# A change to a kernel

A Trainium2 kernel in raw Bass. Each change is traced through the code before it is run; then its result is given, and at the end why.

## The inputs

From the reference program:

~~~python
kernel_name = 'mk_seq_preln_d1_jaxref_r4_826e3a'
_drawn_inputs = setup_inputs
def setup_inputs(seed: int=0):
    np.random.seed(seed)
    _w = jnp.asarray
    def _L0_attn_setup():
        import jax, jax.numpy as jnp
        import numpy as np
        import math
        B, N, E, D = (4, 2048, 256, 64)
        key = jax.random.key(seed)
        kx, kq, kk, kv, ko = jax.random.split(key, 5)
        x = jax.random.normal(kx, (B, N, E), dtype=jnp.float32)
        wq = jnp.sign(jax.random.normal(kq, (D, E), dtype=jnp.float32)) / math.sqrt(E)
        wk = jnp.sign(jax.random.normal(kk, (D, E), dtype=jnp.float32)) / math.sqrt(E)
        wv = jnp.sign(jax.random.normal(kv, (D, E), dtype=jnp.float32)) / math.sqrt(E)
        wo = jnp.sign(jax.random.normal(ko, (E, D), dtype=jnp.float32)) / math.sqrt(D)
        return {'x': x, 'wq': wq, 'wk': wk, 'wv': wv, 'wo': wo}
    _L0_attn_in = _L0_attn_setup()
    def _L0_ffn_setup():
        import jax, jax.numpy as jnp
        import numpy as np
        import math
        BETA = 0.9
        THRESHOLD = 1.0
        NUM_STEPS = 5
        ALPHA = 2.0
        @jax.custom_vjp
        def spike_fn(u):
            return (u > 0).astype(u.dtype)
        def _spike_fwd(u):
            return (spike_fn(u), u)
        def _spike_bwd(u, g):
            s = jnp.pi / 2.0 * ALPHA * u
            return (g * (ALPHA / 2.0) / (1.0 + s * s),)
        spike_fn.defvjp(_spike_fwd, _spike_bwd)
        key = jax.random.key(seed)
        k1, k2, k3 = jax.random.split(key, 3)
        n_embd = 256
        x = jax.random.normal(k1, (4, 512, n_embd), dtype=jnp.float32)
        W_fc = jax.random.normal(k2, (4 * n_embd, n_embd), dtype=jnp.float32) / math.sqrt(n_embd)
        W_proj = jax.random.normal(k3, (n_embd, 4 * n_embd), dtype=jnp.float32) / math.sqrt(4 * n_embd)
        return {'x': x, 'W_fc': W_fc, 'W_proj': W_proj}
    _L0_ffn_in = _L0_ffn_setup()
    _d = {'L0_attn_x': _L0_attn_in['x'], 'L0_attn_wq': _L0_attn_in['wq'], 'L0_attn_wk': _L0_attn_in['wk'], 'L0_attn_wv': _L0_attn_in['wv'], 'L0_attn_wo': _L0_attn_in['wo'], 'L0_ffn_W_fc': _L0_ffn_in['W_fc'], 'L0_ffn_W_proj': _L0_ffn_in['W_proj']}
    _x0 = _d['L0_attn_x']
    _d['L0_attn_x'] = jax.random.normal(jax.random.fold_in(jax.random.key(seed), 1), (8, 1024, 256), dtype=_x0.dtype)
    del _x0
    return _d
def setup_inputs(seed=0):
    import zlib
    import numpy as np
    out = dict(_drawn_inputs(seed))
    spreads = {}
    factors = {}
    for name, (base, spread) in spreads.items():
        noise = np.random.default_rng([zlib.crc32(name.encode()), seed]).standard_normal(out[name].shape)
        drawn = base * np.exp(spread * noise) if base else spread * noise
        out[name] = jnp.asarray(drawn.astype(out[name].dtype))
    for name, factor in factors.items():
        out[name] = (out[name] * factor).astype(out[name].dtype)
    return out
~~~

## The kernel

This version passes the check below. Parts that the changes do not touch are left out, as marked.

~~~python
import concourse.bass as bass
from concourse import mybir
from contextlib import ExitStack
import math
import numpy as np
BATCHES, SEQ, EMB, HEAD, HID = 8, 1024, 256, 64, 1024
P = 128
GROUP = 512
TILES = GROUP // P
GROUPS = BATCHES * SEQ // GROUP
PER_BATCH = SEQ // GROUP
EC = EMB // P
FC = HID // P
GE = TILES * EMB
RING = 4
EPS = 1e-5
ATT_SCALE = math.sqrt(3.0 / HEAD)
BETA, THRESHOLD, NUM_STEPS = 0.9, 1.0, 5
UNROLL = 4
FIRST = 1
LOOPS = (GROUPS - 3 - FIRST) // UNROLL
LAST = FIRST + UNROLL * LOOPS
def spike_counts(y):
    y, one = np.float32(y), np.float32(1.0)
    mem, count = np.float32(0.0), 0
    for _ in range(NUM_STEPS):
        reset = one if mem > np.float32(THRESHOLD) else np.float32(0.0)
        mem = np.float32(np.float32(np.float32(BETA) * mem) + y) - reset * np.float32(THRESHOLD)
        count += int(mem > np.float32(THRESHOLD))
    return count
def spike_thresholds():
    found = []
    for n in range(1, NUM_STEPS + 1):
        low, high = (int(np.float32(v).view(np.int32)) for v in (0.01, 4.0))
        while high - low > 1:
            mid = (low + high) // 2
            if spike_counts(np.int32(mid).view(np.float32)) >= n:
                high = mid
            else:
                low = mid
        found.append(float(np.int32(low).view(np.float32)))
    return found
def build(nc, x, w_kv, w_qq, w_o, w_up, w_down, out):
    f32, f32r = mybir.dt.float32, mybir.dt.float32r
    ACT, ALU = mybir.ActivationFunctionType, mybir.AluOpType
    THETA = spike_thresholds()
# ... lines 47 to 49 left out
    with ExitStack() as ctx:
        def sb(name, shape, dt=f32):
            return ctx.enter_context(nc.sbuf_tensor(name, shape, dt))
        def bank(name):
            return ctx.enter_context(nc.psum_tensor(name, [P, 512], f32))
        def sem(name):
            return ctx.enter_context(nc.semaphore(name))
        wkv_raw = sb("wkv_raw", [P, EC * 2 * HEAD])
        wqq_raw = sb("wqq_raw", [P, EC * 2 * HEAD])
        wo2 = sb("wo2", [P, EMB])
        wkv_h, wkv_l = (sb(f"wkv_{s}", [P, EC, 2 * HEAD], f32r) for s in "hl")
        wqq_h, wqq_l = (sb(f"wqq_{s}", [P, EC, 2 * HEAD], f32r) for s in "hl")
        wup_h, wup_l = (sb(f"wup_{s}", [P, EC, HID], f32r) for s in "hl")
        wdn_h, wdn_l = (sb(f"wdn_{s}", [P, FC, EMB], f32r) for s in "hl")
        ident = sb("ident", [P, P])
        averager = sb("averager", [P, P])
        xs = sb("xs", [P, RING, GE])
        x1 = sb("x1", [P, RING, GE])
        x2n = sb("x2n", [P, GE])
        xT_h, xT_l = (sb(f"xT_{s}", [P, 2, EC, GROUP], f32r) for s in "hl")
        x2T_h, x2T_l = (sb(f"x2T_{s}", [P, 2, EC, GROUP], f32r) for s in "hl")
        qT = sb("qT", [P, 2, GROUP], f32r)
        kvT = sb("kvT", [P, GROUP])
        kv_scaled = sb("kv_scaled", [P, GROUP])
        x_block = sb("x_block", [P, EC * GROUP])
        kv = sb("kv", [P, TILES, 2, 2, HEAD], f32r)
        energy_half = sb("energy_half", [P, HEAD])
        energy = sb("energy", [P, 2, HEAD])
        eo_h, eo_l = (sb(f"eo_{s}", [P, EMB], f32r) for s in "hl")
        relu = sb("relu", [P, 2, GROUP])
        hid = sb("hid", [P, 4, GROUP])
        hid_h, hid_l = (sb(f"hid_{s}", [P, 2, FC, GROUP], f32r) for s in "hl")
        wup_raw = hid[:, :, :].rearrange("p s n -> p (s n)")
        wdn_raw = x1[:, 2:4, :].rearrange("p s n -> p (s n)")
# ... lines 84 to 96 left out
        def by_matmul(r, n):
            return isinstance(r, int) and n < 3
        def turn_banks(n):
            return (work_ps, hid_ps, y_ps)[n]
        def x_turned(r, n, k):
            if by_matmul(r, n):
                return turn_banks(n)[k][:, :]
            return x2n[:, k * GROUP:(k + 1) * GROUP]
        def turn2_banks(r, n):
            return {0: y_ps}.get(n, work_ps) if isinstance(r, int) else work_ps
        def q_bank(r, n):
            return {0: work_ps[1], 2: y_ps[1]}.get(n, work_ps[0]) if isinstance(r, int) else work_ps[0]
        def kv_bank(r, n):
            return {1: y_ps[0]}.get(n, kv_ps) if isinstance(r, int) else kv_ps
        last_banks = work_ps + hid_ps
        first_pair_loaded = sem("first_pair_loaded")
        x_block_loaded = sem("x_block_loaded")
        x_turn, first_x_turn = sem("x_turn"), sem("first_x_turn")
        x_loaded = [sem(f"x_loaded{n}") for n in range(RING)]
        x1_free = [sem(f"x1_free{n}") for n in range(RING)]
        w_loaded = {n: sem(f"w_loaded_{n}") for n in ("kv", "qq", "o", "up", "down")}
        ident_zero, ident_ready, half_ready = sem("ident_zero"), sem("ident_ready"), sem("half_ready")
        averager_ready, mean_done = sem("averager_ready"), sem("mean_done")
        wkv_centred, wqq_centred = sem("wkv_centred"), sem("wqq_centred")
        wkv_high, wkv_ready = sem("wkv_high"), sem("wkv_ready")
        wqq_high, wqq_ready = sem("wqq_high"), sem("wqq_ready")
        wup_high, wup_ready = sem("wup_high"), sem("wup_ready")
        wdn_high, wdn_ready = sem("wdn_high"), sem("wdn_ready")
        stats_done = [sem(f"stats{n}_done") for n in (1, 2)]
        moments_ready = [sem(f"moments{n}_ready") for n in (1, 2)]
        aggregated = [sem(f"moments{n}_aggregated") for n in (1, 2)]
        rstd_ready = [sem(f"rstd{n}_ready") for n in (1, 2)]
        x2n_ready, x2n_turned = sem("x2n_ready"), sem("x2n_turned")
        xT_high, xT_ready = sem("xT_high"), sem("xT_ready")
        x2T_high, x2T_ready = sem("x2T_high"), sem("x2T_ready")
        kvT_done, kvT_ready = sem("kvT_done"), sem("kvT_ready")
        kv_turned, kv_in_scale, kv_high, kv_ready = sem("kv_turned"), sem("kv_in_scale"), sem("kv_high"), sem("kv_ready")
        q_done, q_high, q_ready = sem("q_done"), sem("q_high"), sem("q_ready")
        energy_done, energy_out, energy_ready = sem("energy_done"), sem("energy_out"), sem("energy_ready")
        eo_done, eo_high, eo_ready = sem("eo_done"), sem("eo_high"), sem("eo_ready")
        att_done, x1_ready = sem("att_done"), sem("x1_ready")
        up_done, relu_done, hid_done = sem("up_done"), sem("relu_done"), sem("hid_done")
        hid_high, hid_ready = sem("hid_high"), sem("hid_ready")
        y_done, count_step, out_ready = sem("y_done"), sem("count_step"), sem("out_ready")
        last_y_done, last_step = sem("last_y_done"), sem("last_step")
        y_free = sem("y_free")
        def counted(r, first, per_round):
            assert first > 0 or isinstance(r, int), first
            return r * per_round + first
        def upto(r, n, per=1, plus=0):
            return counted(r, per * n + plus, per * UNROLL)
        def upto_batches(r, n):
            return counted(r, n // PER_BATCH, UNROLL // PER_BATCH)
        def upto_slot(r, n):
            return counted(r, 16 * (n // RING + 1), 16 * UNROLL // RING)
        BLOCK_LOADS = 16 * 4 * EC
        BY_MATMUL = 3
        def steps(eng, step):
            for i in range(0, FIRST):
                step(0, i)
            with eng.Fori(0, LOOPS) as r:
                for j in range(UNROLL):
                    step(r, FIRST + j)
            for i in range(LAST, GROUPS + 1):
                step(0, i)
        def there(r, n):
            return not isinstance(r, int) or 0 <= n < GROUPS
        def is_first(r, i):
            return isinstance(r, int) and i == 0
        def is_last(r, n):
            return isinstance(r, int) and n == GROUPS - 1
        def lane(r, n, which):
            return 1 if isinstance(r, int) and n == 1 else which
        def closes_batch(n):
            return n % PER_BATCH == PER_BATCH - 1
        block = ctx.enter_context(nc.Block())
        @block.sync
        def _(sp):
            def load(r, n):
                if there(r, n - RING):
                    sp.wait_ge(x1_ready, upto(r, n - RING + 1))
                sp.dma_start(xs[:, n % RING, :], x_d[r * UNROLL + n, :, :]).then_inc(x_loaded[n % RING], 16)
            def load_blocks(r, n):
                if not isinstance(r, int) or n > BY_MATMUL:
                    sp.wait_ge(x_turn, upto(r, n - BY_MATMUL))
                for i in range(4):
                    for k in range(EC):
                        dst = x_block[32 * i:32 * (i + 1), k * GROUP:(k + 1) * GROUP]
                        sp.dma_start(dst.rearrange("q (t b e) -> q t b e", t=TILES, b=4), x_blocks[r * UNROLL + n, i, k])\
                            .then_inc(x_block_loaded, 16)
            def store(r, n):
                sp.wait_ge(out_ready, upto(r, n + 1, 2))
                sp.dma_start(out_d[r * UNROLL + n, :, :], x1[:, n % RING, :]).then_inc(x1_free[n % RING], 16)
            def store_last(first, end):
                sp.wait_ge(last_step, end * (NUM_STEPS + 1))
                n, cols = GROUPS - 1, slice(first * EMB, end * EMB)
                sp.dma_start(out_d[n, :, cols], x1[:, n % RING, cols]).then_inc(x1_free[n % RING], 16)
            def step(r, i):
                if there(r, i + RING) and not (isinstance(r, int) and i < 0):
                    load_blocks(r, i + RING)
                if there(r, i + RING + 1):
                    load(r, i + RING + 1)
                if there(r, i - 1):
                    store(r, i - 1)
            sp.dma_start(wkv_raw[:, :], w_kv).then_inc(w_loaded["kv"], 16)
            for pair, loaded in enumerate((first_pair_loaded, x_loaded[0])):
                cols = slice(pair * GE // 2, (pair + 1) * GE // 2)
                sp.dma_start(xs[:, 0, cols], x_d[0, :, cols]).then_inc(loaded, 16)
            sp.dma_start(wqq_raw[:, :], w_qq).then_inc(w_loaded["qq"], 16)
            load(0, 1)
            sp.dma_start(wup_raw, w_up).then_inc(w_loaded["up"], 16)
            sp.dma_start(wdn_raw, w_down).then_inc(w_loaded["down"], 16)
            sp.dma_start(wo2[:, :], w_o).then_inc(w_loaded["o"], 16)
            load(0, 2)
            load(0, 3)
# ... lines 212 to 226 left out
        def _(pool):
# ... lines 228 to 234 left out
            def inverse_deviation(r, n, which):
                pool.wait_ge(moments_ready[which], upto(r, n + 1))
                b = lane(r, n, which)
                power = rstd2[:, :] if which else rstd1[:, n % RING, :]
                nc.gpsimd.tensor_tensor(power, ve[b][:, :], neg_half[:, :], ALU.pow)\
                    .then_inc(rstd_ready[which], 1)
            def low_half_of_weights(out_high, raw, high, low, ready, h):
                pool.wait_ge(out_high, h + 1)
                chunks = slice(h * high.shape[1] // 2, (h + 1) * high.shape[1] // 2)
                nc.gpsimd.tensor_tensor(low[:, chunks, :], raw.rearrange("p (k n) -> p k n", k=low.shape[1])[:, chunks, :],
                                        high[:, chunks, :].bitcast(f32), ALU.subtract).then_inc(ready, 1)
            def x_low_half(r, n):
                for k in range(EC):
                    pool.wait_ge(xT_high, upto(r, n, EC, k + 1))
                    last = nc.gpsimd.tensor_tensor(xT_l[:, n % 2, k, :], x_turned(r, n, k),
                                                   xT_h[:, n % 2, k, :].bitcast(f32), ALU.subtract)
                last.then_inc(xT_ready, 1)
            def low_half(r, i, c):
                pool.wait_ge(hid_high, upto(r, i, FC, c + 1))
                nc.gpsimd.tensor_tensor(hid_l[:, i % 2, c, :], hid[:, c % 4, :], hid_h[:, i % 2, c, :].bitcast(f32),
                                        ALU.subtract).then_inc(hid_ready, 1)
            def step(r, i):
                for c in range(FC):
                    if c == 1 and there(r, i + 3):
                        inverse_deviation(r, 2 if is_first(r, i) else i + 3, 0)
                    if c == 4 and there(r, i + 1):
                        inverse_deviation(r, i + 1, 1)
                    if c == 2 and there(r, i + 3) and not is_first(r, i):
                        x_low_half(r, i + 3)
                    if there(r, i):
                        low_half(r, i, c)
                if is_first(r, i):
                    inverse_deviation(r, 3, 0)
            inverse_deviation(0, 0, 0)
            inverse_deviation(0, 1, 0)
            low_half_of_weights(wup_high, wup_raw, wup_h, wup_l, wup_ready, 0)
            low_half_of_weights(wup_high, wup_raw, wup_h, wup_l, wup_ready, 1)
            low_half_of_weights(wdn_high, wdn_raw, wdn_h, wdn_l, wdn_ready, 0)
            low_half_of_weights(wdn_high, wdn_raw, wdn_h, wdn_l, wdn_ready, 1)
            inverse_deviation(0, 0, 1)
            steps(pool, step)
        @block.scalar
        def _(act):
            def high_half_of_weights(centred, raw, high, out_high):
                act.wait_ge(centred, 1)
                nc.scalar.activation(high[:, :, :], raw, ACT.Copy).then_inc(out_high, 1)
            def half_of_columns(loaded, raw, high, out_high, h):
                act.wait_ge(loaded, 16)
                chunks = slice(h * high.shape[1] // 2, (h + 1) * high.shape[1] // 2)
                nc.scalar.activation(high[:, chunks, :], raw.rearrange("p (k n) -> p k n", k=high.shape[1])[:, chunks, :],
                                     ACT.Copy).then_inc(out_high, 1)
            def rectify(r, i, c):
                act.wait_ge(up_done, upto(r, i, FC, c + 1))
                if there(r, i - 1) or c > 1:
                    act.wait_ge(hid_done, upto(r, i, FC, c - 1))
                nc.scalar.activation(relu[:, c % 2, :], hid_ps[c % 2][:, :], ACT.Relu).then_inc(relu_done, 1)
            def square(r, i, c):
                act.wait_ge(relu_done, upto(r, i, FC, c + 1))
                if there(r, i - 1) or c > 3:
                    act.wait_ge(hid_ready, upto(r, i, FC, c - 3))
                nc.scalar.activation(hid[:, c % 4, :], relu[:, c % 2, :], ACT.Square).then_inc(hid_done, 1)
            def high_half(r, i, c):
                act.wait_ge(hid_done, upto(r, i, FC, c + 1))
                nc.scalar.activation(hid_h[:, i % 2, c, :], hid[:, c % 4, :], ACT.Copy).then_inc(hid_high, 1)
            def kvT_out(r, n):
                act.wait_ge(kvT_done, upto(r, n + 1))
                if there(r, n - 1):
                    act.wait_ge(kv_turned, upto(r, n))
                nc.scalar.activation(kvT[:, :], kv_bank(r, n)[:, :], ACT.Copy).then_inc(kvT_ready, 1)
            def kv_high_half(r, n):
                act.wait_ge(kv_in_scale, upto(r, n + 1))
                if there(r, n - 1):
                    act.wait_ge(energy_done, upto(r, n))
                src = kv_scaled[:, :].rearrange("p (a d) -> p a d", d=HEAD)
                dst = kv[:, :, :, 0, :].rearrange("p t s d -> p (t s) d")
                nc.scalar.activation(dst, src, ACT.Copy).then_inc(kv_high, 1)
            def q_high_half(r, n):
                act.wait_ge(q_done, upto(r, n + 1))
                if there(r, n - 2):
                    act.wait_ge(att_done, upto(r, n - 1))
                nc.scalar.activation(qT[:, n % 2, :], q_bank(r, n)[:, :], ACT.Copy).then_inc(q_high, 1)
            def energy_first_half(r, n):
                act.wait_ge(energy_done, upto(r, n + 1))
                if there(r, n - PER_BATCH):
                    act.wait_ge(energy_ready, upto_batches(r, n - 1))
                nc.scalar.activation(energy_half[:, :], e_ps[:, 0:HEAD], ACT.Copy, scale=ATT_SCALE)\
                    .then_inc(energy_out, 1)
            def eo_high_half(r, n):
                act.wait_ge(eo_done, upto_batches(r, n + 1))
                if there(r, n - 2):
                    act.wait_ge(att_done, upto(r, n - 1))
                nc.scalar.activation(eo_h[:, :], e_ps[:, 0:EMB], ACT.Copy).then_inc(eo_high, 1)
            def xT_high_half(r, n):
                if by_matmul(r, n):
                    act.wait_ge(first_x_turn, n + 1)
                else:
                    act.wait_ge(x_turn, upto(r, n + 1 - BY_MATMUL))
                if there(r, n - 2):
                    act.wait_ge(q_done, upto(r, n - 1))
                for k in range(EC):
                    nc.scalar.activation(xT_h[:, n % 2, k, :], x_turned(r, n, k), ACT.Copy).then_inc(xT_high, 1)
            def x2T_high_half(r, n):
                act.wait_ge(x2n_turned, upto(r, n + 1))
                if there(r, n - 2):
                    act.wait_ge(up_done, upto(r, n - 1, FC))
                for k in range(EC):
                    nc.scalar.activation(x2T_h[:, n % 2, k, :], turn2_banks(r, n)[k][:, :], ACT.Copy).then_inc(x2T_high, 1)
            def first_step():
                for c in range(FC):
# ... lines 344 to 361 left out
            def step(r, i):
                if is_first(r, i):
                    first_step()
                    return
                for c in range(FC):
                    if there(r, i):
                        rectify(r, i, c)
                        if c:
                            high_half(r, i, c - 1)
                        square(r, i, c)
                    if c == 0 and there(r, i + 2):
                        q_high_half(r, i + 2)
                    if there(r, i + 2) and closes_batch(i + 2):
                        if c == 1:
                            energy_first_half(r, i + 2)
                        if c == 2:
                            eo_high_half(r, i + 2)
                    if c == 1 and there(r, i + 3):
                        xT_high_half(r, i + 3)
                    if c == 6 and there(r, i + 3):
                        kvT_out(r, i + 3)
                    if c == 6 and there(r, i + 1):
                        x2T_high_half(r, i + 1)
                if there(r, i):
                    high_half(r, i, FC - 1)
                if there(r, i + 3):
                    kv_high_half(r, i + 3)
            high_half_of_weights(wkv_centred, wkv_raw[:, :], wkv_h, wkv_high)
            high_half_of_weights(wqq_centred, wqq_raw[:, :], wqq_h, wqq_high)
            xT_high_half(0, 0)
            xT_high_half(0, 1)
            kvT_out(0, 0)
            kv_high_half(0, 0)
            half_of_columns(w_loaded["up"], wup_raw, wup_h, wup_high, 0)
            q_high_half(0, 0)
            kvT_out(0, 1)
            kv_high_half(0, 1)
            half_of_columns(w_loaded["up"], wup_raw, wup_h, wup_high, 1)
            energy_first_half(0, PER_BATCH - 1)
            q_high_half(0, 1)
            eo_high_half(0, PER_BATCH - 1)
            half_of_columns(w_loaded["down"], wdn_raw, wdn_h, wdn_high, 0)
            half_of_columns(w_loaded["down"], wdn_raw, wdn_h, wdn_high, 1)
            x2T_high_half(0, 0)
            steps(act, step)
        @block.vector
        def _(dve):
            def as_f32(half):
                return half.bitcast(f32)
            nc.vector.memset(credit[:, 0:1], 0.0).then_inc(y_free, 2)
            for n, s in enumerate(x1_free):
                nc.vector.memset(credit[:, 1 + n:2 + n], 0.0).then_inc(s, 16)
            def low_half_of_weights(out_high, raw, high, low, ready):
                dve.wait_ge(out_high, 1)
                nc.vector.tensor_tensor(low[:, :, :], raw.rearrange("p (k n) -> p k n", k=low.shape[1]),
                                        as_f32(high[:, :, :]), ALU.subtract).then_inc(ready, 1)
            def centre_weights(loaded, raw, first, centred):
                dve.wait_ge(loaded, 16)
                dve.wait_ge(mean_done, first + 1)
                w = raw.rearrange("p (k n) -> p k n", k=EC)
                mean = (y_ps[0], e_ps)[first][:, 0:2 * HEAD].unsqueeze(1).broadcast_to([P, EC, 2 * HEAD])
                nc.vector.tensor_tensor(w, w, mean, ALU.subtract).then_inc(centred, 1)
            def kv_scale(r, n):
                dve.wait_ge(kv_turned, upto(r, n + 1))
                dve.wait_ge(rstd_ready[0], upto(r, n + 1))
                if there(r, n - 1):
                    dve.wait_ge(kv_ready, upto(r, n))
                by_token = rstd1[:, n % RING, :].unsqueeze(2).broadcast_to([P, TILES, 2 * HEAD])
                nc.vector.tensor_tensor(kv_scaled[:, :].rearrange("p (t d) -> p t d", t=TILES),
                                        kv_bank(r, n)[:, :].rearrange("p (t d) -> p t d", t=TILES),
                                        by_token, ALU.mult).then_inc(kv_in_scale, 1)
            def kv_low_half(r, n):
                dve.wait_ge(kv_high, upto(r, n + 1))
                src = kv_scaled[:, :].rearrange("p (a d) -> p a d", d=HEAD)
                high = kv[:, :, :, 0, :].rearrange("p t s d -> p (t s) d")
                low = kv[:, :, :, 1, :].rearrange("p t s d -> p (t s) d")
                nc.vector.tensor_tensor(low, src, as_f32(high), ALU.subtract).then_inc(kv_ready, 1)
            def moments(r, n, which):
                b = lane(r, n, which)
# ... lines 441 to 459 left out
            def normalise(r, n):
                dve.wait_ge(rstd_ready[1], upto(r, n + 1))
                if there(r, n - 1):
                    dve.wait_ge(x2n_turned, upto(r, n))
                    if there(r, n + 2):
                        dve.wait_ge(xT_ready, upto(r, n + 3))
                for t in range(TILES):
                    cols = slice(t * EMB, (t + 1) * EMB)
                    last = nc.vector.tensor_scalar(x2n[:, cols], x1[:, n % RING, cols], mv[1][:, t, 0:1],
                                                   rstd2[:, t:t + 1], ALU.subtract, ALU.mult)
                    if t % 2:
                        last.then_inc(x2n_ready, 1)
            def residual(r, n):
                dve.wait_ge(att_done, upto(r, n + 1))
                dve.wait_ge(x1_free[n % RING], upto_slot(r, n))
                for t in range(TILES):
                    cols = slice(t * EMB, (t + 1) * EMB)
                    att = work_ps[t // 2][:, (t % 2) * EMB:(t % 2 + 1) * EMB]
                    last = nc.vector.scalar_tensor_tensor(x1[:, n % RING, cols], att, rstd1[:, n % RING, t:t + 1],
                                                          xs[:, n % RING, cols], ALU.mult, ALU.add)
                last.then_inc(x1_ready, 1)
                dve.wait_ge(x1_ready, upto(r, n + 1))
            def xT_low_half(r, n):
                for k in range(EC):
                    dve.wait_ge(xT_high, upto(r, n, EC, k + 1))
                    last = nc.vector.tensor_tensor(xT_l[:, n % 2, k, :], x_turned(r, n, k),
                                                   as_f32(xT_h[:, n % 2, k, :]), ALU.subtract)
                last.then_inc(xT_ready, 1)
            def x2T_low_half(r, n):
                for k in range(EC):
                    dve.wait_ge(x2T_high, upto(r, n, EC, k + 1))
                    last = nc.vector.tensor_tensor(x2T_l[:, n % 2, k, :], turn2_banks(r, n)[k][:, :],
                                                   as_f32(x2T_h[:, n % 2, k, :]), ALU.subtract)
                last.then_inc(x2T_ready, 1)
            def turn_blocks(r, n):
                dve.wait_ge(x_block_loaded, counted(r, BLOCK_LOADS * (n - BY_MATMUL + 1), BLOCK_LOADS * UNROLL))
                dve.wait_ge(x2n_turned, upto(r, n - 2))
                nc.vector.transpose(x2n[:, :], x_block[:, :]).then_inc(x_turn, 1)
            def q_low_half(r, n):
                dve.wait_ge(q_high, upto(r, n + 1))
                nc.vector.tensor_tensor(qT[HEAD:P, n % 2, :], q_bank(r, n)[HEAD:P, :],
                                        as_f32(qT[HEAD:P, n % 2, :]), ALU.subtract).then_inc(q_ready, 1)
            def energy_sum(r, n):
                dve.wait_ge(energy_out, upto_batches(r, n + 1))
                if there(r, n - PER_BATCH):
                    dve.wait_ge(eo_done, upto_batches(r, n - 1))
                for twice in range(2):
                    last = nc.vector.scalar_tensor_tensor(energy[:, twice, :], e_ps[:, HEAD:P], ATT_SCALE,
                                                          energy_half[:, :], ALU.mult, ALU.add)
                last.then_inc(energy_ready, 1)
            def eo_low_half(r, n):
                dve.wait_ge(eo_high, upto_batches(r, n + 1))
                nc.vector.tensor_tensor(eo_l[:, :], e_ps[:, 0:EMB], as_f32(eo_h[:, :]), ALU.subtract)\
                    .then_inc(eo_ready, 1)
            PAIR_OPS = 2 * (NUM_STEPS + 1)
            COUNTED = PAIR_OPS - 2
            def spikes(r, n, pair, ops):
                for o in ops:
                    level, a = o // 2, o % 2
                    y = y_ps[pair][:, a * EMB:(a + 1) * EMB]
                    acc = cnt[:, pair, a, :]
                    cols = slice((2 * pair + a) * EMB, (2 * pair + a + 1) * EMB)
                    if o == 0:
                        dve.wait_ge(y_done, upto(r, n, 2, pair + 1))
                        if pair:
                            dve.wait_ge(out_ready, upto(r, n, 2, 1))
                    if 2 <= o < PAIR_OPS - 1:
                        dve.wait_ge(count_step, upto(r, n, 2 * COUNTED, pair * COUNTED + o - 1))
                    if o == PAIR_OPS - 1:
                        dve.wait_ge(y_free, upto(r, n, 2, pair + 3))
                    if level == 0:
                        nc.vector.tensor_scalar(acc, y, THETA[0], None, ALU.is_gt).then_inc(count_step, 1)
                    elif level < NUM_STEPS:
                        nc.vector.scalar_tensor_tensor(acc, y, THETA[level], acc, ALU.is_gt, ALU.add)\
                            .then_inc(y_free if o == PAIR_OPS - 3 else count_step, 1)
                    else:
                        nc.vector.scalar_tensor_tensor(x1[:, n % RING, cols], acc, 1.0 / NUM_STEPS,
                                                       x1[:, n % RING, cols], ALU.mult, ALU.add)\
                            .then_inc(out_ready if o == PAIR_OPS - 1 else count_step, 1)
            def last_spikes(t):
                cols = slice(t * EMB, (t + 1) * EMB)
# ... lines 541 to 543 left out
                dve.wait_ge(out_ready, 2 * (GROUPS - 1))
                nc.vector.tensor_scalar(acc, y, THETA[0], None, ALU.is_gt).then_inc(last_step, 1)
                for level in range(1, NUM_STEPS):
                    dve.wait_ge(last_step, t * (NUM_STEPS + 1) + level)
# ... lines 548 to 550 left out
                nc.vector.scalar_tensor_tensor(mine, acc, 1.0 / NUM_STEPS, mine, ALU.mult, ALU.add)\
                    .then_inc(last_step, 1)
            def first_moments(r, n):
                if isinstance(r, int) and n == 0:
                    dve.wait_ge(first_pair_loaded, 16)
                else:
                    dve.wait_ge(x_loaded[n % RING], upto_slot(r, n))
                moments(r, n, 0)
            def first_step():
# ... lines 560 to 569 left out
                x2T_low_half(0, 1)
                first_moments(0, 3)
                kv_scale(0, 3)
                kv_low_half(0, 3)
            def step(r, i):
                if is_first(r, i):
                    first_step()
                    return
                if there(r, i + 3):
                    turn_blocks(r, i + 3)
                    first_moments(r, i + 3)
                if there(r, i + 2):
                    q_low_half(r, i + 2)
                if there(r, i + 2) and closes_batch(i + 2):
                    energy_sum(r, i + 2)
                if there(r, i + 2) and closes_batch(i + 2):
                    eo_low_half(r, i + 2)
                if there(r, i + 1):
                    residual(r, i + 1)
                    moments(r, i + 1, 1)
                if is_last(r, i - 1):
                    for t in range(TILES):
                        last_spikes(t)
                    return
                if there(r, i - 1):
                    spikes(r, i - 1, 0, range(0, PAIR_OPS // 2))
                if there(r, i + 1):
                    normalise(r, i + 1)
                if there(r, i - 1):
                    spikes(r, i - 1, 0, range(PAIR_OPS // 2, PAIR_OPS))
                if there(r, i + 1):
                    x2T_low_half(r, i + 1)
                if there(r, i + 3):
                    kv_scale(r, i + 3)
                    kv_low_half(r, i + 3)
                if there(r, i - 1):
                    spikes(r, i - 1, 1, range(PAIR_OPS))
            centre_weights(w_loaded["kv"], wkv_raw[:, :], 0, wkv_centred)
            centre_weights(w_loaded["qq"], wqq_raw[:, :], 1, wqq_centred)
            first_moments(0, 0)
            low_half_of_weights(wkv_high, wkv_raw[:, :], wkv_h, wkv_l, wkv_ready)
            xT_low_half(0, 0)
            low_half_of_weights(wqq_high, wqq_raw[:, :], wqq_h, wqq_l, wqq_ready)
            first_moments(0, 1)
            xT_low_half(0, 1)
            kv_scale(0, 0)
            kv_low_half(0, 0)
            q_low_half(0, 0)
            kv_scale(0, 1)
            kv_low_half(0, 1)
            energy_sum(0, PER_BATCH - 1)
            q_low_half(0, 1)
            eo_low_half(0, PER_BATCH - 1)
            residual(0, 0)
            moments(0, 0, 1)
            normalise(0, 0)
            x2T_low_half(0, 0)
            steps(dve, step)
        @block.tensor
        def _(pe):
            mm = nc.tensor.matmul
            pe.wait_ge(ident_ready, 1)
            def three(dst, a, b, start, stop):
                mm(dst, a[0], b[0], start=start, stop=False)
                mm(dst, a[0], b[1], start=False, stop=False)
                return mm(dst, a[1], b[0], start=False, stop=stop)
            def keep_warm(rounds, idle=y_ps[1]):
                with pe.Fori(0, rounds) as _:
                    for _ in range(UNROLL):
                        nc.tensor.transpose(idle[:, 0:P], ident[:, :], ident[:, :])
            def turn_first(r, n):
                if n == 2:
                    pe.wait_ge(x2T_ready, 1)
                for t in range(TILES):
                    if n:
                        pe.wait_ge(x_loaded[n], 16)
                    elif t % 2 == 0:
                        pe.wait_ge((first_pair_loaded, x_loaded[0])[t // 2], 16)
                    for k in range(EC):
                        at = t * EMB + k * P
                        last = nc.tensor.transpose(turn_banks(n)[k][:, t * P:(t + 1) * P], xs[:, n, at:at + P], ident[:, :])
                last.then_inc(first_x_turn, 1)
            def average_weights(loaded, raw, first):
                pe.wait_ge(loaded, 16)
                for k in range(EC):
                    last = mm((y_ps[0], e_ps)[first][:, 0:2 * HEAD], averager[:, :], raw[:, k * 2 * HEAD:(k + 1) * 2 * HEAD],
                              start=(k == 0), stop=(k == EC - 1))
                last.then_inc(mean_done, 1)
            def turn_second(r, n):
                for t in range(TILES):
                    if t % 2 == 0:
                        pe.wait_ge(x2n_ready, upto(r, n, 2, t // 2 + 1))
                    for k in range(EC):
                        at = t * EMB + k * P
                        last = nc.tensor.transpose(turn2_banks(r, n)[k][:, t * P:(t + 1) * P], x2n[:, at:at + P],
                                                   ident[:, :])
                last.then_inc(x2n_turned, 1)
            def project_kv(r, n):
                pe.wait_ge(xT_ready, upto(r, n + 1))
                if there(r, n - 2):
                    pe.wait_ge(kv_ready, upto(r, n))
                if isinstance(r, int) and n == 0:
                    pe.wait_ge(wkv_ready, 1)
                for k in range(EC):
                    last = three(kv_bank(r, n)[:, :], (wkv_h[:, k, :], wkv_l[:, k, :]),
                                 (xT_h[:, n % 2, k, :], xT_l[:, n % 2, k, :]), k == 0, k == EC - 1)
                last.then_inc(kvT_done, 1)
            def turn_kv(r, n):
                pe.wait_ge(kvT_ready, upto(r, n + 1))
                for t in range(TILES):
                    cols = slice(t * P, (t + 1) * P)
                    last = nc.tensor.transpose(kv_bank(r, n)[:, cols], kvT[:, cols], ident[:, :])
                last.then_inc(kv_turned, 1)
            def project_q(r, n):
                if isinstance(r, int) and n < 3:
                    pe.wait_ge(xT_ready, n + 1)
                    pe.wait_ge(wqq_ready, 1)
                else:
                    pe.wait_ge(x2T_ready, upto(r, n - 1))
                for k in range(EC):
                    last = three(q_bank(r, n)[:, :], (wqq_h[:, k, :], wqq_l[:, k, :]),
                                 (xT_h[:, n % 2, k, :], xT_l[:, n % 2, k, :]), k == 0, k == EC - 1)
                last.then_inc(q_done, 1)
            def energy_sum(r, n):
                pe.wait_ge(kv_ready, upto(r, n + 1))
                if not closes_batch(n):
                    if there(r, n - PER_BATCH):
                        pe.wait_ge(eo_ready, upto_batches(r, n))
                for t in range(TILES):
                    flat = [kv[:, t, s, :, :].rearrange("p h d -> p (h d)") for s in range(2)]
                    last = mm(e_ps[:, 0:P], flat[1], flat[0], start=(t == 0 and not closes_batch(n)),
                              stop=(t == TILES - 1 and closes_batch(n)))
                last.then_inc(energy_done, 1)
            def energy_times_wo(r, n):
                pe.wait_ge(energy_ready, upto_batches(r, n + 1))
                if isinstance(r, int) and n == PER_BATCH - 1:
                    pe.wait_ge(w_loaded["o"], 16)
                mm(e_ps[:, 0:EMB], energy[:, :, :].rearrange("p t d -> p (t d)"), wo2[:, :],
                   start=True, stop=True).then_inc(eo_done, 1)
            def attend(r, n):
                pe.wait_ge(eo_ready, upto_batches(r, n + PER_BATCH))
                pe.wait_ge(q_ready, upto(r, n + 2 if there(r, n + 1) and not (isinstance(r, int) and n == 1) else n + 1))
                for t in range(TILES):
                    dst = work_ps[t // 2][:, (t % 2) * EMB:(t % 2 + 1) * EMB]
                    q = qT[:, n % 2, t * P:(t + 1) * P]
                    mm(dst, q, eo_h[:, :], start=True, stop=False)
                    last = mm(dst, q, eo_l[:, :], start=False, stop=True)
                last.then_inc(att_done, 1)
            def project_up(r, i, c):
                if c == 0:
                    pe.wait_ge(x2T_ready, upto(r, i + 1))
                    if isinstance(r, int) and i == 0:
                        pe.wait_ge(wup_ready, 2)
                if there(r, i - 1) or c > 1:
                    pe.wait_ge(relu_done, upto(r, i, FC, c - 1))
                for k in range(EC):
                    cols = slice(c * P, (c + 1) * P)
# ... lines 727 to 729 left out
            def project_down(r, n, c):
                t, half = c // 2, c % 2
                if isinstance(r, int) and n == 0 and c == 0:
                    pe.wait_ge(wdn_ready, 2)
                if c < 2:
                    pe.wait_ge(hid_ready, upto(r, n, FC, (c + 1) * FC // 2))
                if c % 4 == 0:
                    pe.wait_ge(y_free, upto(r, n, 2, t // 2 + 1))
                dst = y_ps[t // 2][:, (t % 2) * EMB:(t % 2 + 1) * EMB]
                cols = slice(t * P, (t + 1) * P)
# ... lines 740 to 744 left out
            def last_project_down(t, halves):
                cols = slice(t * P, (t + 1) * P)
                for half in halves:
                    pe.wait_ge(hid_ready, (GROUPS - 1) * FC + (half + 1) * FC // 2)
                    for f in range(half * FC // 2, (half + 1) * FC // 2):
                        last = three(last_banks[t][:, 0:EMB], (hid_h[:, (GROUPS - 1) % 2, f, cols],
                                                               hid_l[:, (GROUPS - 1) % 2, f, cols]),
                                     (wdn_h[:, f, :], wdn_l[:, f, :]), f == 0, f == FC - 1)
                if 1 in halves:
                    last.then_inc(last_y_done, 1)
# ... lines 755 to 773 left out
            def step(r, i):
                if is_first(r, i):
                    first_step()
                    return
                if is_last(r, i - 1):
                    last_project_down(0, [0])
                    last_project_down(1, [0])
                    last_project_down(0, [1])
                    last_project_down(1, [1])
                    last_project_down(2, [0, 1])
                    last_project_down(3, [0, 1])
                    return
                for c in range(FC):
                    if there(r, i):
                        project_up(r, i, c)
                    if there(r, i - 1):
                        project_down(r, i - 1, c)
                    if c == 0 and there(r, i + 2):
                        project_q(r, i + 2)
                    if c == 1 and there(r, i + 2):
                        energy_sum(r, i + 2)
                    if c == 2 and there(r, i + 2) and closes_batch(i + 2):
                        energy_times_wo(r, i + 2)
                    if c == 3 and there(r, i + 1):
                        attend(r, i + 1)
                    if c == 6 and there(r, i + 3):
                        project_kv(r, i + 3)
                    if c == 6 and there(r, i + 1):
                        turn_second(r, i + 1)
                    if c == 7 and there(r, i + 3):
                        turn_kv(r, i + 3)
            keep_warm(4)
            pe.wait_ge(averager_ready, 1)
            average_weights(w_loaded["kv"], wkv_raw, 0)
            average_weights(w_loaded["qq"], wqq_raw, 1)
            turn_first(0, 0)
            turn_first(0, 1)
            keep_warm(8)
            project_kv(0, 0)
            project_q(0, 0)
            turn_kv(0, 0)
            project_kv(0, 1)
            project_q(0, 1)
            turn_kv(0, 1)
            energy_sum(0, 0)
            energy_sum(0, 1)
            keep_warm(4)
            energy_times_wo(0, PER_BATCH - 1)
            keep_warm(2)
            attend(0, 0)
            keep_warm(16)
            turn_second(0, 0)
            keep_warm(4, work_ps[1])
            steps(pe, step)
def kernel(L0_attn_x, L0_attn_wq, L0_attn_wk, L0_attn_wv, L0_attn_wo, L0_ffn_W_fc, L0_ffn_W_proj):
    import concourse.bacc as bacc
    from concourse.bass_utils import run_bass_kernel_spmd
    def chunks(w):
        rows, n = w.shape
        return np.ascontiguousarray(w.reshape(rows // P, P, n).transpose(1, 0, 2).reshape(P, -1))
# ... lines 834 to 844 left out
    args = [nc.dram_tensor(f"{n}_dram", a.shape, mybir.dt.float32, kind="ExternalInput").ap()
            for n, a in arrays.items()]
    out = nc.dram_tensor("out_dram", (BATCHES * SEQ, EMB), mybir.dt.float32, kind="ExternalOutput").ap()
# ... lines 848 to 851 left out
~~~

## The check

Each version is built for the chip and then run in the instruction-level simulator with its race detector on. The run must end, and the outputs must be finite and agree with the reference within bounds. A version can fail by a data race, a semaphore race, a deadlock, NaN or inf, wrong values, a read of memory that it has not written, or a refusal by the build. The simulator fills memory that was never written with NaN and refuses most reads of bytes that still belong to an earlier tile.

## Change 1, to the kernel above

~~~diff
--- before.py
+++ after.py
@@ -58,7 +58,7 @@
         wqq_raw = sb("wqq_raw", [P, EC * 2 * HEAD])
         wo2 = sb("wo2", [P, EMB])
         wkv_h, wkv_l = (sb(f"wkv_{s}", [P, EC, 2 * HEAD], f32r) for s in "hl")
-        wqq_h, wqq_l = (sb(f"wqq_{s}", [P, EC, 2 * HEAD], f32r) for s in "hl")
+        wq_hl = sb("wq_hl", [P, EC, 2, HEAD], f32r)
         wup_h, wup_l = (sb(f"wup_{s}", [P, EC, HID], f32r) for s in "hl")
         wdn_h, wdn_l = (sb(f"wdn_{s}", [P, FC, EMB], f32r) for s in "hl")
         ident = sb("ident", [P, P])
@@ -117,9 +117,9 @@
         w_loaded = {n: sem(f"w_loaded_{n}") for n in ("kv", "qq", "o", "up", "down")}
         ident_zero, ident_ready, half_ready = sem("ident_zero"), sem("ident_ready"), sem("half_ready")
         averager_ready, mean_done = sem("averager_ready"), sem("mean_done")
-        wkv_centred, wqq_centred = sem("wkv_centred"), sem("wqq_centred")
+        wkv_centred, wq_centred = sem("wkv_centred"), sem("wq_centred")
         wkv_high, wkv_ready = sem("wkv_high"), sem("wkv_ready")
-        wqq_high, wqq_ready = sem("wqq_high"), sem("wqq_ready")
+        wq_high, wq_ready = sem("wq_high"), sem("wq_ready")
         wup_high, wup_ready = sem("wup_high"), sem("wup_ready")
         wdn_high, wdn_ready = sem("wdn_high"), sem("wdn_ready")
         stats_done = [sem(f"stats{n}_done") for n in (1, 2)]
@@ -131,7 +131,7 @@
         x2T_high, x2T_ready = sem("x2T_high"), sem("x2T_ready")
         kvT_done, kvT_ready = sem("kvT_done"), sem("kvT_ready")
         kv_turned, kv_in_scale, kv_high, kv_ready = sem("kv_turned"), sem("kv_in_scale"), sem("kv_high"), sem("kv_ready")
-        q_done, q_high, q_ready = sem("q_done"), sem("q_high"), sem("q_ready")
+        q_done, q_high, q_rest, q_ready = sem("q_done"), sem("q_high"), sem("q_rest"), sem("q_ready")
         energy_done, energy_out, energy_ready = sem("energy_done"), sem("energy_out"), sem("energy_ready")
         eo_done, eo_high, eo_ready = sem("eo_done"), sem("eo_high"), sem("eo_ready")
         att_done, x1_ready = sem("att_done"), sem("x1_ready")
@@ -255,7 +255,7 @@
                                         ALU.subtract).then_inc(hid_ready, 1)
             def step(r, i):
                 for c in range(FC):
-                    if c == 1 and there(r, i + 3):
+                    if c == (1 if is_first(r, i) else 3) and there(r, i + 3):
                         inverse_deviation(r, 2 if is_first(r, i) else i + 3, 0)
                     if c == 4 and there(r, i + 1):
                         inverse_deviation(r, i + 1, 1)
@@ -312,7 +312,7 @@
                 act.wait_ge(q_done, upto(r, n + 1))
                 if there(r, n - 2):
                     act.wait_ge(att_done, upto(r, n - 1))
-                nc.scalar.activation(qT[:, n % 2, :], q_bank(r, n)[:, :], ACT.Copy).then_inc(q_high, 1)
+                nc.scalar.activation(qT[0:HEAD, n % 2, :], q_bank(r, n)[0:HEAD, :], ACT.Copy).then_inc(q_high, 1)
             def energy_first_half(r, n):
                 act.wait_ge(energy_done, upto(r, n + 1))
                 if there(r, n - PER_BATCH):
@@ -387,21 +387,22 @@
                 if there(r, i + 3):
                     kv_high_half(r, i + 3)
             high_half_of_weights(wkv_centred, wkv_raw[:, :], wkv_h, wkv_high)
-            high_half_of_weights(wqq_centred, wqq_raw[:, :], wqq_h, wqq_high)
+            act.wait_ge(wq_centred, 1)
+            nc.scalar.activation(wq_hl[:, :, 0, :], wqq_raw.rearrange("p (k s n) -> p k s n", k=EC, s=2)[:, :, 0, :], ACT.Copy).then_inc(wq_high, 1)
             xT_high_half(0, 0)
             xT_high_half(0, 1)
+            half_of_columns(w_loaded["up"], wup_raw, wup_h, wup_high, 0)
             kvT_out(0, 0)
+            q_high_half(0, 0)
+            half_of_columns(w_loaded["up"], wup_raw, wup_h, wup_high, 1)
+            kvT_out(0, 1)
             kv_high_half(0, 0)
-            half_of_columns(w_loaded["up"], wup_raw, wup_h, wup_high, 0)
-            q_high_half(0, 0)
-            kvT_out(0, 1)
+            q_high_half(0, 1)
             kv_high_half(0, 1)
-            half_of_columns(w_loaded["up"], wup_raw, wup_h, wup_high, 1)
+            half_of_columns(w_loaded["down"], wdn_raw, wdn_h, wdn_high, 0)
             energy_first_half(0, PER_BATCH - 1)
-            q_high_half(0, 1)
+            half_of_columns(w_loaded["down"], wdn_raw, wdn_h, wdn_high, 1)
             eo_high_half(0, PER_BATCH - 1)
-            half_of_columns(w_loaded["down"], wdn_raw, wdn_h, wdn_high, 0)
-            half_of_columns(w_loaded["down"], wdn_raw, wdn_h, wdn_high, 1)
             x2T_high_half(0, 0)
             steps(act, step)
         @block.vector
@@ -426,6 +427,8 @@
                 dve.wait_ge(rstd_ready[0], upto(r, n + 1))
                 if there(r, n - 1):
                     dve.wait_ge(kv_ready, upto(r, n))
+                    if not isinstance(r, int) or n > 2:
+                        dve.wait_ge(q_ready, upto(r, n))
                 by_token = rstd1[:, n % RING, :].unsqueeze(2).broadcast_to([P, TILES, 2 * HEAD])
                 nc.vector.tensor_tensor(kv_scaled[:, :].rearrange("p (t d) -> p t d", t=TILES),
                                         kv_bank(r, n)[:, :].rearrange("p (t d) -> p t d", t=TILES),
@@ -497,8 +500,13 @@
                 nc.vector.transpose(x2n[:, :], x_block[:, :]).then_inc(x_turn, 1)
             def q_low_half(r, n):
                 dve.wait_ge(q_high, upto(r, n + 1))
-                nc.vector.tensor_tensor(qT[HEAD:P, n % 2, :], q_bank(r, n)[HEAD:P, :],
-                                        as_f32(qT[HEAD:P, n % 2, :]), ALU.subtract).then_inc(q_ready, 1)
+                if there(r, n - 1):
+                    dve.wait_ge(kv_ready, upto(r, n))
+                nc.vector.tensor_tensor(kv_scaled[HEAD:P, :], q_bank(r, n)[0:HEAD, :],
+                                        as_f32(qT[0:HEAD, n % 2, :]), ALU.subtract).then_inc(q_rest, 1)
+                dve.wait_ge(q_rest, upto(r, n + 1))
+                nc.vector.tensor_tensor(qT[HEAD:P, n % 2, :], q_bank(r, n)[HEAD:P, :], kv_scaled[HEAD:P, :], ALU.add)\
+                    .then_inc(q_ready, 1)
             def energy_sum(r, n):
                 dve.wait_ge(energy_out, upto_batches(r, n + 1))
                 if there(r, n - PER_BATCH):
@@ -577,11 +585,12 @@
                     return
                 if there(r, i + 3):
                     turn_blocks(r, i + 3)
-                    first_moments(r, i + 3)
                 if there(r, i + 2):
                     q_low_half(r, i + 2)
                 if there(r, i + 2) and closes_batch(i + 2):
                     energy_sum(r, i + 2)
+                if there(r, i + 3):
+                    first_moments(r, i + 3)
                 if there(r, i + 2) and closes_batch(i + 2):
                     eo_low_half(r, i + 2)
                 if there(r, i + 1):
@@ -605,18 +614,20 @@
                 if there(r, i - 1):
                     spikes(r, i - 1, 1, range(PAIR_OPS))
             centre_weights(w_loaded["kv"], wkv_raw[:, :], 0, wkv_centred)
-            centre_weights(w_loaded["qq"], wqq_raw[:, :], 1, wqq_centred)
+            centre_weights(w_loaded["qq"], wqq_raw[:, :], 1, wq_centred)
             first_moments(0, 0)
             low_half_of_weights(wkv_high, wkv_raw[:, :], wkv_h, wkv_l, wkv_ready)
             xT_low_half(0, 0)
-            low_half_of_weights(wqq_high, wqq_raw[:, :], wqq_h, wqq_l, wqq_ready)
+            dve.wait_ge(wq_high, 1)
+            nc.vector.tensor_tensor(wq_hl[:, :, 1, :], wqq_raw.rearrange("p (k s n) -> p k s n", k=EC, s=2)[:, :, 0, :], as_f32(wq_hl[:, :, 0, :]),
+                                    ALU.subtract).then_inc(wq_ready, 1)
+            xT_low_half(0, 1)
             first_moments(0, 1)
-            xT_low_half(0, 1)
             kv_scale(0, 0)
             kv_low_half(0, 0)
-            q_low_half(0, 0)
             kv_scale(0, 1)
             kv_low_half(0, 1)
+            q_low_half(0, 0)
             energy_sum(0, PER_BATCH - 1)
             q_low_half(0, 1)
             eo_low_half(0, PER_BATCH - 1)
@@ -683,12 +694,14 @@
             def project_q(r, n):
                 if isinstance(r, int) and n < 3:
                     pe.wait_ge(xT_ready, n + 1)
-                    pe.wait_ge(wqq_ready, 1)
+                    pe.wait_ge(wq_ready, 1)
                 else:
                     pe.wait_ge(x2T_ready, upto(r, n - 1))
+                both = [wq_hl[:, k, :, :].rearrange("p s d -> p (s d)") for k in range(EC)]
+                mm(q_bank(r, n)[:, :], both[0], xT_h[:, n % 2, 0, :], start=True, stop=False)
                 for k in range(EC):
-                    last = three(q_bank(r, n)[:, :], (wqq_h[:, k, :], wqq_l[:, k, :]),
-                                 (xT_h[:, n % 2, k, :], xT_l[:, n % 2, k, :]), k == 0, k == EC - 1)
+                    mm(q_bank(r, n)[0:HEAD, :], wq_hl[:, k, 0, :], xT_l[:, n % 2, k, :], start=False, stop=False)
+                last = mm(q_bank(r, n)[:, :], both[1], xT_h[:, n % 2, 1, :], start=False, stop=True)
                 last.then_inc(q_done, 1)
             def energy_sum(r, n):
                 pe.wait_ge(kv_ready, upto(r, n + 1))
@@ -808,7 +821,7 @@
             average_weights(w_loaded["qq"], wqq_raw, 1)
             turn_first(0, 0)
             turn_first(0, 1)
-            keep_warm(8)
+            keep_warm(3)
             project_kv(0, 0)
             project_q(0, 0)
             turn_kv(0, 0)
@@ -817,11 +830,11 @@
             turn_kv(0, 1)
             energy_sum(0, 0)
             energy_sum(0, 1)
-            keep_warm(4)
+            keep_warm(2)
             energy_times_wo(0, PER_BATCH - 1)
             keep_warm(2)
             attend(0, 0)
-            keep_warm(16)
+            keep_warm(12)
             turn_second(0, 0)
             keep_warm(4, work_ps[1])
             steps(pe, step)
~~~

### Trace

1. The hunks in the diff's order:
- `wqq_h`, `wqq_l` become one buffer `wq_hl` [P, EC, 2, HEAD]; the semaphores are renamed and `q_rest` is added.
- Pool: `inverse_deviation(i+3, 0)` moves from c==1 to c==3, except in step 0.
- ACT: `q_high_half` covers partitions 0:64 only; the set-up order changes.
- DVE: `kv_scale` gains a wait on `q_ready` for n > 2.
- DVE: `q_low_half` becomes two instructions through `kv_scaled[HEAD:P]`.
- DVE: `first_moments(i+3)` moves behind `q_low_half` and `energy_sum`; the set-up order changes.
- PE: `project_q` issues 4 matmuls instead of 6; some `keep_warm` counts fall.

2. Values of q. The first matmul uses `both[0]`, the 128 columns [wh|wl] of k=0, on xh with `start=True`. Rows 0:64 hold wh·xh and rows 64:128 hold wl·xh. Two matmuls then add wh·xl for k=0,1 into rows 0:64, and the last adds `both[1]` on xh to all 128 rows. Row by row this is the old three-term sum, split in two parts. DVE forms top − qh in `kv_scaled[64:128]`, then adds the bottom rows into `qT[64:128]`. So qh + ql equals the full q, and `attend` still contracts 128 rows against `eo`, which is duplicated by `energy[:, twice]`. This does not presume that the two halves of `wqq_raw` are the same weights, since both parts of `wq_hl` are read from its first half; the old `q_low_half` did, as it subtracted the high half, read from qT[64:128], of duplicated rows.

3. Accumulation bits. The Trainium skill's PSUM page says that a starting matmul clears the bits of its bank over the quadrants it writes, and later ones add where bits are set. The first matmul covers all four quadrants and 512 columns. The two 64-row matmuls touch quadrants 0 and 1, whose bits are set, so they add. The last adds in all four. Correct.

4. Operand legality. `wq_hl[:, k, :, :]` flattens to 128 contiguous elements. `wq_hl[:, k, 0, :]` is 64 columns, and its output starts at partition 0. The first DVE op has one PSUM input and one SBUF input, both starting at partition 0, with the output at 64. The second has PSUM at 64 and SBUF at 64. Each has one PSUM tensor input, as that page demands, and only one SBUF tensor input, so no pair of SBUF inputs in different quadrants exists.

5. Who writes `wq_hl`? ACT writes [.,.,0,.] after `wq_centred`; DVE waits `wq_high` 1, writes [.,.,1,.] and raises `wq_ready`; PE waits `wq_ready` 1 for n < 3. Later n follow in PE order. Both halves are written first. No use of the old names remains in the printed lines; `first_step` is partly left out.

6. `qT` reuse. ACT's write of slot n%2 waits `att_done` n−1, which is attend(n−2). DVE's write follows `q_high` n+1. Rows 64:128 are no longer written by ACT, and DVE writes them in full before `q_ready`. PE's `attend` waits `q_ready`, which carries ACT's write too. Ordered.

7. Is the scratch `kv_scaled` safe against ACT? `kv_high_half(n)` reads it. DVE's `kv_low_half(n)` waits `kv_high` n+1 before DVE reaches any later `q_low_half`. The ACT read is therefore finished. The RAW between the two q ops is closed by `dve.wait_ge(q_rest, upto(r, n + 1))`, with n = 0, 1, 2, ... in order.

8. Same-engine overwrites of `kv_scaled`. In set-up, `kv_low_half(0,1)` reads it and `q_low_half(0,0)` next writes rows 64:128 with only `q_high` 1 waited. `q_low_half(0,1)` writes them after q_low_half(0,0)'s second op read them, waiting `q_high` 2 and `kv_ready` 1. In step 1, q_low_half(3) waits `kv_ready` 3, one short of kv_low_half(3)'s 4, with only `turn_blocks` between. Are these races? All are write-after-read on DVE. The skill's Vector page says that the next op does not start until the pipe empties, apart from its not-held case, and warns only about read-after-write. The PSUM page calls the VectorE queue strict FIFO. An earlier instruction streams its reads before a later one writes. The residual doubt is whether the detector demands a semaphore here: `kv_scale`'s waits on `kv_ready` and `q_ready` show that the author sometimes added one.

9. Write-after-write on the scratch. kv_scale(1) wrote it; DVE passed `kv_high` 2, which rests on `kv_in_scale` 2. q_low_half(0)'s first write is known through `q_rest`. In a middle trip, kv_scale(n) waits `q_ready` n, so q_low_half(n−1) is done. kv_scale(2), in `first_step`, has no such wait. However, attend(0) waited `q_ready` 2, and residual(0) waited `att_done` before it, so it is covered.

10. Set-up deadlock? PE: project_kv(0), project_q(0) (needs `wq_ready`), turn_kv(0) (needs `kvT_ready` 1). ACT: up half 0, kvT_out(0), q_high(0), up half 1, kvT_out(1), which needs `kv_turned` 1 and `kvT_done` 2. PE supplies both. DVE kv_scale(0) needs `kv_turned` 1 and `rstd_ready` 1. ACT's kv_high(0) then needs `kv_in_scale` 1. q_high(1) needs `q_done` 2. kv_high(1) needs `energy_done` 1, from PE after turn_kv(1) and `kv_ready` 1. DVE kv_low(1) follows, then q_low(0). energy_sum needs `energy_out`, which follows `energy_done` 2. q_low(1) gives `q_ready` 2 for attend(0). Every wait has an earlier supplier.

11. Steps. At step i, kv_scale(i+3) needs `q_ready` i+3, from q_low_half(i+2) earlier in the same step. At i=12 it needs 15, from q_low_half(14). In `first_step`, kv_scale(0,3) is near the end; where q_low_half(0,2) stands is left out. The Pool at c==3 needs moments(i+3), behind q_low_half and energy_sum, which need ACT only through c==1. ACT's square at c=4 is the first to need this step's Pool output (hid_low 0), which Pool gives before c==3. No cycle.

12. `rstd1` moves later on Pool, but `kv_scale` still waits `rstd_ready`, and that wait precedes the next moments(·,0) on DVE. `moments` is partly left out. x_low_half at c==2 needs only `xT_high`.

13. Weighing. The numbers add up, the new buffers are written before use, and no wait lacks a supplier. The riskiest access is `q_low_half`'s write to `kv_scaled[HEAD:P]`. ACT's read is closed by `dve.wait_ge(kv_high, upto(r, n + 1))`, and DVE's own reads by in-order execution. The forecast is a pass, with a data race flagged at that write as the main alternative.

Verdict before the run: it passes the check (chance of passing: 70 in 100).

### Result

The version failed with a data race.

~~~text
RaceCondition: Single-core race (core 0)
WRITE(kv_scaled) without proper synchronization with prior op READ(kv_scaled) which is DVE instruction #37, but this WRITE is only synchronized with DVE instructions through #36.
Prior Instruction I-1511 : DVE TensorTensor wait:S[kv_high]>=2 out=[dt.float32r@kv_set+64:[[1024, 128], [128, 8], [1, 64]]] in=[dt.float32@kv_scaled_set:[[512, 128], [1, 512]], dt.float32@kv_set:[[1024, 128], [128, 8], [1, 64]]] op=AluOpType.subtract  update:S[kv_ready]++1
Current Instruction I-1513 : DVE TensorTensor wait:S[q_high]>=1 out=[dt.float32@kv_scaled_set+32768:[[512, 64], [1, 512]]] in=[dt.float32@work_ps1_set:[[512, 64], [1, 512]], dt.float32@qT_set:[[1024, 64], [1, 512]]] op=AluOpType.subtract  update:S[q_rest]++1
~~~

## Trying a fix

Step 8 located this write-after-read but trusted in-order execution. I-1511, `kv_low_half(0, 1)`, is DVE instruction #37; I-1513, `q_low_half(0, 0)`, waits only `q_high` 1, synchronizing through #36. It needs `kv_ready` 2, as does `q_low_half(0, 1)`; later steps need n + 1, not n.

~~~diff
--- before.py
+++ after.py
@@ -408,4 +408,5 @@
         @block.vector
         def _(dve):
+            kv_split, q_split = [], []
             def as_f32(half):
                 return half.bitcast(f32)
@@ -430,4 +431,6 @@
                     if not isinstance(r, int) or n > 2:
                         dve.wait_ge(q_ready, upto(r, n))
+                    elif q_split:
+                        dve.wait_ge(q_ready, len(q_split))
                 by_token = rstd1[:, n % RING, :].unsqueeze(2).broadcast_to([P, TILES, 2 * HEAD])
                 nc.vector.tensor_tensor(kv_scaled[:, :].rearrange("p (t d) -> p t d", t=TILES),
@@ -440,4 +443,5 @@
                 low = kv[:, :, :, 1, :].rearrange("p t s d -> p (t s) d")
                 nc.vector.tensor_tensor(low, src, as_f32(high), ALU.subtract).then_inc(kv_ready, 1)
+                kv_split.append(n)
             def moments(r, n, which):
                 b = lane(r, n, which)
@@ -501,6 +505,8 @@
             def q_low_half(r, n):
                 dve.wait_ge(q_high, upto(r, n + 1))
-                if there(r, n - 1):
-                    dve.wait_ge(kv_ready, upto(r, n))
+                if isinstance(r, int) and n < 3:
+                    dve.wait_ge(kv_ready, len(kv_split))
+                else:
+                    dve.wait_ge(kv_ready, upto(r, n + 1))
                 nc.vector.tensor_tensor(kv_scaled[HEAD:P, :], q_bank(r, n)[0:HEAD, :],
                                         as_f32(qT[0:HEAD, n % 2, :]), ALU.subtract).then_inc(q_rest, 1)
@@ -508,4 +514,5 @@
                 nc.vector.tensor_tensor(qT[HEAD:P, n % 2, :], q_bank(r, n)[HEAD:P, :], kv_scaled[HEAD:P, :], ALU.add)\
                     .then_inc(q_ready, 1)
+                q_split.append(n)
             def energy_sum(r, n):
                 dve.wait_ge(energy_out, upto_batches(r, n + 1))
~~~

Set-up's q splits now wait for both issued `kv_low_half` reads, and steps from n = 3 wait for n + 1, raised at the end of the previous step. For n = 2 the count follows what DVE has already emitted, in either order of the left-out lines, so it cannot wait on a later instruction. `kv_scale` gets the same cover. The waits add no buffer. The remaining risk is another race in the reordered set-up that this one hid. Chance of passing: 84 in 100.

The patched version failed with a data race.

~~~text
RaceCondition: Single-core race (core 0)
WRITE(kv_scaled) without proper synchronization with prior op READ(kv_scaled) which is DVE instruction #39, but this WRITE is only synchronized with DVE instructions through #38.
Prior Instruction I-1516 : DVE TensorTensor wait:S[q_rest]>=1 out=[dt.float32r@qT_set+65536:[[1024, 64], [1, 512]]] in=[dt.float32@work_ps1_set+32768:[[512, 64], [1, 512]], dt.float32@kv_scaled_set+32768:[[512, 64], [1, 512]]] op=AluOpType.add  update:S[q_ready]++1
Current Instruction I-1522 : DVE TensorTensor wait:S[kv_ready]>=2 out=[dt.float32@kv_scaled_set+32768:[[512, 64], [1, 512]]] in=[dt.float32@work_ps0_set:[[512, 64], [1, 512]], dt.float32@qT_set+512:[[1024, 64], [1, 512]]] op=AluOpType.subtract  update:S[q_rest]++1
~~~

### A second try, on top of the first

The first fault is gone; another race it hid shows. I-1516, DVE instruction #39, is the second op of `q_low_half(0, 0)`: it reads `kv_scaled[HEAD:P]` and raises `q_ready` to 1. I-1522 is the first op of `q_low_half(0, 1)` and rewrites those rows. DVE has waited `q_rest` 1, which proves #38, the first op. Its later waits, `energy_out`, `q_high` 2 and `kv_ready` 2, do not cover #39. Change 1 set this off by using one scratch for successive splits, and step 8 again trusted queue order. The split of n must wait `q_ready` n before rewriting the scratch. Placed in `q_low_half`, the wait serves every n, including n = 2; from n = 3, `kv_scale(n)` already supplies it between splits.

~~~diff
--- before.py
+++ after.py
@@ -509,4 +509,6 @@
                 else:
                     dve.wait_ge(kv_ready, upto(r, n + 1))
+                if there(r, n - 1):
+                    dve.wait_ge(q_ready, upto(r, n))
                 nc.vector.tensor_tensor(kv_scaled[HEAD:P, :], q_bank(r, n)[0:HEAD, :],
                                         as_f32(qT[0:HEAD, n % 2, :]), ALU.subtract).then_inc(q_rest, 1)
~~~

The wait reaches `q_ready` n only when the previous split's second op has finished reading, so #39 precedes I-1522. That op stands earlier in DVE's own queue and n = 0 skips the wait, so no deadlock is added. Both earlier readers of the scratch, the kv split and the q split, are now covered, and `kv_scale` waits for the q split. A further race in the left-out part of `first_step` remains possible. Chance of passing: 87 in 100.

The patched version passed the check.

The run confirms both orderings: `q_low_half` now waits for the reads of `kv_low_half` and of the split before it. The patched version was not run on a chip. This cures the race and keeps the change. Two details of the first try need correcting. The bound #36 comes from the earlier `kv_high` 2 wait, which rests on `kv_in_scale` 2, and not from `q_high` 1. And `q_low_half(0, 1)` was already ordered after #37, because `energy_out` 1 rests on `energy_done` 2 and that on `kv_ready` 2. From n = 3 the `q_ready` wait in `q_low_half` repeats the one in `kv_scale(n)`. The `elif q_split` wait and the n + 1 count for later steps were never tested alone. DVE can no longer issue these overwrites ahead of the reads' completion.

## Why change 1 failed

The rule is that this checker wants, before DVE overwrites what an earlier DVE instruction reads, a semaphore wait or an explicit drain that proves the earlier read finished. Both messages show it. Before the change only `kv_scale` wrote `kv_scaled`, behind `kv_ready` n, while `q_low_half` worked in place in `qT`.

On a chip neither pair should do harm. By the Vector page's held model, I-1513's output starts at partition 64 (quadrant 2) and #37's at quadrant 0, so I-1513 starts only after every earlier Vector instruction has finished. I-1522 is held in the same way: the `energy_sum` outputs in front of it start in quadrant 0 and its own in quadrant 2. That is a model; no chip run was made.

The trace in hindsight. Step 8 had both places that the runs flagged, and named the right doubt, but the forecast went against it: "An earlier instruction streams its reads before a later one writes." It took queue order for completion and quoted the pipe-empty sentence without working out whether the write is held. Its last sentence held the hint: `kv_scale` waits DVE's own `kv_ready` before overwriting `kv_scaled`. Step 13 repeats the error.

Step 8 also named `q_low_half(3)`, which waited `kv_ready` 3 where 4 was needed. No run flagged that place by itself; the patched version waits for 4 there.

Step 9 called `kv_scale(2)` covered by `q_ready` 2, though step 11 admits that the place of `q_low_half(0, 2)` is left out. If that split comes first, 2 does not cover it. The patched version waits for as many splits as DVE has already been given, which holds in either order.

To carry over. When a change lends an existing buffer to a new writer on the same Vector queue, find for each new write the semaphore wait that proves the last read complete, directly or through a chain over other engines, or an explicit drain between the two, first trip included, because this checker does not accept program order. Count the new writer's own earlier reads too. Judge the chip separately by the held rule.
